# A change to a kernel

A Trainium2 kernel in raw Bass. Each change is traced through the code before it is run; then its result is given, and at the end why.

## The inputs

The reference program's inputs, by name, type and shape:

~~~text
x: float32 [1250, 512]
src: int32 [40000]
dst: int32 [40000]
edge_attr_20: float32 [40000, 20]
edge_attr_3: float32 [40000, 3]
edge_weight: float32 [40000]
L0_gnn_W1: float32 [512, 512]
L0_gnn_b1: float32 [512]
L0_gnn_W2: float32 [512, 512]
L0_gnn_b2: float32 [512]
L1_gnn_W_self1: float32 [512, 512]
L1_gnn_W_neigh1: float32 [512, 512]
L1_gnn_b1: float32 [512]
L1_gnn_W_self2: float32 [512, 512]
L1_gnn_W_neigh2: float32 [512, 512]
L1_gnn_b2: float32 [512]
L2_gnn_W: float32 [512, 512]
L2_gnn_bias: float32 [512]
L3_gnn_W_in2f_s: float32 [128, 128]
L3_gnn_W_in2f_v: float32 [128, 128]
L3_gnn_Wf1: float32 [20, 128]
L3_gnn_bf1: float32 [128]
L3_gnn_Wf2: float32 [128, 768]
L3_gnn_bf2: float32 [768]
L3_gnn_W1_s: float32 [256, 128]
L3_gnn_W1_v: float32 [256, 128]
L3_gnn_W2_s: float32 [128, 128]
L3_gnn_W2_v: float32 [128, 128]
~~~

## The kernel

This version passes the check below. Parts that the changes do not touch are left out, as marked.

~~~python
import math
from contextlib import ExitStack
import numpy as np
import concourse.bass as bass
from concourse import mybir
P = 128
N, D, E = 1250, 512, 40000
NT = (N + P - 1) // P
TAIL = N - (NT - 1) * P
KT = D // P
PIECES = [(0, 512), (512, 512), (1024, N - 1024)]
EP, EJ = 125, 320
# ... lines 13 to 60 left out
C_ONE, C_Y, C_R, C_SRC, C_DST = 20, 21, 24, 25, 26
ATT = 21
# ... lines 63 to 65 left out
MSG = 8 * P
Y0 = float(1.0 / np.sqrt(4.0 * np.pi))
Y1_SCALE = float(np.sqrt(3.0 / (4.0 * np.pi)))
EPS = 1e-5
# ... lines 70 to 74 left out
def build(nc, x, src, dst, edge_attr_20, edge_attr_3, edge_weight,
# ... lines 76 to 84 left out
    z_table = nc.dram_tensor("z_table", [N, D], f32, kind="Internal").ap()
    ctx = ExitStack()
    with ctx:
        def sb(name, shape, dt=f32):
            return ctx.enter_context(nc.sbuf_tensor(name, shape, dt))
        def sem(name):
            return ctx.enter_context(nc.semaphore(name))
        adj_t = sb("adj_t", [P, 2 * AW_COLS])
        adj = adj_t[:, :].rearrange("p (k n) -> p k n", k=2)
        with nc.sbuf_tensor("dense", [P, NT * D + 2 * KT * N], f32) as dense:
            pass
        dense_r = sb("dense_r", [P, NT * D + 2 * KT * N], f32r)
        xb = dense[:, 0:NT * D].rearrange("p (t n) -> p t n", t=NT)
        T1 = dense[:, NT * D:NT * D + KT * N].rearrange("p (k n) -> p k n", k=KT)
        T2 = dense[:, NT * D + KT * N:NT * D + 2 * KT * N].rearrange("p (k n) -> p k n", k=KT)
        xa_t = sb("xa", [P, NT * D])
        xa = xa_t[:, :].rearrange("p (t n) -> p t n", t=NT)
        wring = sb("wring", [P, 2, KT, D])
        shared = sb("shared", [P, N + D])
# ... lines 104 to 106 left out
        bias_sb = shared[:, N:N + D]
        iota = sb("iota", [P, P])
        ident = sb("ident", [P, P])
# ... lines 110 to 117 left out
        ybuf = sb("ybuf", [P, D])
# ... lines 119 to 126 left out
        b1col = sb("b1col", [P, KT])
# ... lines 128 to 173 left out
        assert KT * N <= 5000
        xT0 = adj_t[:, 0:KT * N].rearrange("p (k n) -> p k n", k=KT)
        at[0] = 0
        agg = carve(P, NT * MSG)
        zg = carve(P, 2 * GROUP * D).rearrange("p (s c n) -> p s c n", s=2, c=GROUP)
        recg = carve(P, 2 * GROUP * SRC_COLS).rearrange("p (s c w) -> p s c w", s=2, c=GROUP)
        side = carve(P, 2 * GROUP * SIDE).rearrange("p (s c w) -> p s c w", s=2, c=GROUP)
        dsti = carve(P, 2 * GROUP, i32).rearrange("p (s c) -> p s c", s=2)
        msg = carve(P, GROUP * (MSG + P)).rearrange("p (c n) -> p c n", c=GROUP)
        h32 = carve(P, D)
        att = carve(P, 2 * GROUP * PRODUCTS * ATT, bf16).rearrange("p (s c k w) -> p s c k w", s=2, c=GROUP, k=PRODUCTS)
        att_rest = carve(P, GROUP * ATT).rearrange("p (c w) -> p c w", c=GROUP)
        fT = carve(PRODUCTS * ATT, 2 * D, bf16).rearrange("p (s n) -> p s n", s=2)
        identb = carve(P, P, bf16)
        sp = carve(P, D)
        vy = carve(P, GROUP * P).rearrange("p (c n) -> p c n", c=GROUP)
        oh = carve(P, GROUP * P).rearrange("p (c n) -> p c n", c=GROUP)
        aT = carve(P, 2 * MSG).rearrange("p (s m n) -> p s m n", s=2, m=8)
        wf2_hi, wf2_lo = [dense_r[:, NT * D + 2 * N + k * D:NT * D + 2 * N + (k + 1) * D] for k in range(2)]
# ... lines 193 to 199 stand in the diff
        def wcarve(parts, n, dt=f32):
            words = n if dt != bf16 else n // 2
            v = wl[0:parts, wl_at[0]:wl_at[0] + words]
            wl_at[0] += words
            return v if dt == f32 else v.bitcast(dt)
        in_w = wcarve(P, 2 * P).rearrange("p (k n) -> p k n", k=2)
        w1s = wcarve(P, 2 * P).rearrange("p (k n) -> p k n", k=2)
        w1v = wcarve(P, 2 * P).rearrange("p (k n) -> p k n", k=2)
        w2sv = wcarve(P, 2 * P).rearrange("p (k n) -> p k n", k=2)
        wf1_f = wcarve(PRODUCTS * ATT, P)
        wf1_h = wcarve(PRODUCTS * ATT, P, bf16)
        wf1_sb = wcarve(PRODUCTS * ATT, P, bf16)
        part_w = wcarve(PRODUCTS * ATT, 4)
        wf2_sb = wcarve(P, D)
        bf2_f = wcarve(P, D)
        bf2_t = wcarve(P, D)
        bf2_lo = wcarve(P, D)
        half_t = wcarve(P, 1)
        stat = ybuf[:, 0:2 * NT].rearrange("p (k t) -> p k t", k=2)
        wf2_raw = T1[:, 0, 0:D]
        ps = [ctx.enter_context(nc.psum_tensor(f"ps{i}", [P, 512], f32)) for i in range(6)]
        ps67 = ctx.enter_context(nc.psum_tensor("ps67", [P, 1024], f32))
        bank = [ps[i][:, :] for i in range(6)] + [ps67[:, 0:512], ps67[:, 512:1024]]
        fT_bank = bank[0].bitcast(bf16)[0:PRODUCTS * ATT, 0:D]
# ... lines 224 to 253 left out
        var_ready, std_ready = sem("var_ready"), sem("std_ready")
# ... lines 255 to 265 left out
        blk_done, blk_added = sem("blk_done"), sem("blk_added")
        full = sem("full")
        done = {name: sem("done_" + name) for name, _ in STAGES}
        w_in = [sem(f"w_in{k}") for k in range(2)]
        bias_in, b1_in = sem("bias_in"), sem("b1_in")
        z_out = sem("z_out")
        l3w_in, l3w_ready = sem("l3w_in"), sem("l3w_ready")
        in_w_ready = sem("in_w_ready")
        rec_in = [sem(f"rec_in{k}") for k in range(2)]
        z_in = [[sem(f"z_in{s}{c}") for c in range(GROUP)] for s in range(2)]
        dsti_ready, att_step, side_ready = sem("dsti_ready"), sem("att_step"), sem("side_ready")
        fT_done, fT_ready, u_done, sp_ready, h_ready = sem("fT_done"), sem("fT_ready"), sem("u_done"), sem("sp_ready"), sem("h_ready")
        hi_ready, lo_ready = sem("hi_ready"), sem("lo_ready")
        sp_chain = sem("sp_chain")
        vy_first, vy_chain = sem("vy_first"), sem("vy_chain")
        oh_ready = sem("oh_ready")
        filt_done, msg_a, msg_ready, cmul_ready = sem("filt_done"), sem("msg_a"), sem("msg_ready"), sem("cmul_ready")
        scat_chunk = sem("scat_chunk")
# ... lines 284 to 290 stand in the diff
        class Chain:
            def __init__(self, eng, s):
                self.eng, self.s, self.n = eng, s, 0
            def __call__(self, ins):
                self.n += 1
                ins.then_inc(self.s, 1)
                self.eng.wait_ge(self.s, self.n)
        first = {}
        total = 0
        for name, count in STAGES:
            first[name] = total
            total += count
        place = [(name, k) for name, count in STAGES for k in range(count)]
        def rows_of(t):
            return P if t < NT - 1 else TAIL
        PAIR_SCATTERED = 16 * len(DMA_COLS) // 2
        SRC_STEPS = EJ // STAGED
        AB_IT = PAIR_CHUNKS // (2 * AB)
# ... lines 309 to 311 left out
        def _(sp_eng):
# ... lines 313 to 330 left out
            sp_eng.dma_start(xa[:, 0:NT - 1, :], x[0:(NT - 1) * P, :].rearrange("(t p) n -> p t n", p=P)).then_inc(x_in, 16)
            sp_eng.dma_start(xa[0:TAIL, NT - 1, :], x[(NT - 1) * P:N, :]).then_inc(x_in, 16)
# ... lines 333 to 368 left out
            loads = [(in_w[:, 0, :], w_in_s), (in_w[:, 1, :], w_in_v),
                     (w1s, w1_s.rearrange("(f k) c -> f k c", k=2)), (w1v, w1_v.rearrange("(f k) c -> f k c", k=2)),
                     (w2sv[:, 0, :], w2_s), (w2sv[:, 1, :], w2_v), (bf2_t, bf2[0:D].partition_broadcast(P)),
                     (wf2_raw, wf2[:, 0:D])]
# ... lines 373 to 378 left out
            def load_group(i, s):
                g = 2 * i + s
                if not isinstance(i, int) or i > 0:
                    wait_alone(sp_eng, att_step, 4 * (g - 1))
                    wait_alone(sp_eng, side_ready, g - 1)
                    wait_alone(sp_eng, dsti_ready, g - 1)
                for slot, c, n in items_of(g) if isinstance(g, int) else [(g, 0, GROUP)]:
                    at = sp_eng.value_load(src_at[0:1, ds(slot, 1)], min_val=0, max_val=EMPTY * SRC_COLS)
                    sp_eng.dma_start(recg[:, s, c:c + n, :].rearrange("p c w -> p (c w)"),
                                     tsrc[:, ds(at, n * SRC_COLS)]).then_inc(rec_in[s], 16)
            for k in range(3):
                sp_eng.wait_ge(src_scat[k], 16 * STAGED * len(range(k, SRC_STEPS, 3)))
            sp_eng.wait_ge(full, first["l2_agg"] + NT)
            sp_eng.wait_ge(done["slots"], 1)
            load_group(0, 0)
            load_group(0, 1)
            with sp_eng.Fori(1, LOOP_TO + 1) as i:
                load_group(i, 0)
# ... lines 397 to 402 stand in the diff
            link = Chain(pool, gchain)
            link(g.memset(window[:, :], 0.0))
            link(g.memset(window[:, LJ - 1:LJ], 1.0))
            link(g.memset(onesb, 1.0))
            link(g.memset(zeros_w, 0.0))
            link(g.iota(iota[:, :], [[1, P]], base=0, channel_multiplier=0, allow_small_or_imprecise_dtypes=True))
            link(g.iota(pcol[:, :], [[0, 1]], base=0, channel_multiplier=1, allow_small_or_imprecise_dtypes=True))
            link(g.iota(chunk_no, [[P, 4]], base=0, channel_multiplier=1, allow_small_or_imprecise_dtypes=True))
            link(g.tensor_scalar(ident[:, :], iota[:, :], pcol[:, :], None, ALU.is_equal))
            link(g.tensor_scalar(trib, iota[:, :], pcol[:, :], None, ALU.is_gt))
            for h in range(2):
                link(g.tensor_scalar(tri2[:, h * LJ:(h + 1) * LJ], iota[0:LJ, 0:LJ], pcol[0:LJ, :], None, ALU.is_gt))
                link(g.tensor_copy(ident2[h * LJ:(h + 1) * LJ, :], ident[h * LJ:(h + 1) * LJ, h * LJ:(h + 1) * LJ]))
            link(g.tensor_copy(iotab[:, :], iota[:, :]))
            for h in range(4):
                w = min(P, PAIR_CHUNKS - h * P)
                last = g.tensor_scalar(chunk_iota[:, h * P:h * P + w], iota[:, 0:w], float(h * P - PAIR_CHUNKS // 2), None, ALU.add)
                if h < 3:
# ... lines 421 to 425 left out
            g.memset(xa[:, NT - 1, :], 0.0).then_inc(x_in, 1)
# ... lines 427 to 458 left out
            def split(i, s):
# ... lines 460 to 466 left out
                g.tensor_tensor(att_rest, x, parts[:, :, 0, :], ALU.subtract).then_inc(att_step, 1)
# ... lines 468 to 470 left out
                g.tensor_tensor(parts[:, :, 5, :], att_rest, parts[:, :, 3, :], ALU.subtract).then_inc(att_step, 1)
# ... lines 472 to 488 left out
            def hidden_lo(i, s):
# ... lines 490 to 493 left out
                g.tensor_tensor(h_lo[:, s, :], h32, h_hi[:, s, :], ALU.subtract).then_inc(lo_ready, 1)
# ... lines 495 to 497 left out
                    split(i + 1, s)
                if one:
                    count = chunks_of(2 * i + s + 1)
                    gather(*nxt, 0)
                    gather(*nxt, 1)
                    hidden_lo(*nxt)
                    for c in range(2, count):
                        gather(*nxt, c)
            pool.wait_ge(full, first["l2_agg"] + NT)
            g.memset(agg, 0.0).then_inc(agg_zero, 1)
            split(0, 0)
            split(0, 1)
            for c in range(GROUP):
                gather(0, 0, c)
            hidden_lo(0, 0)
            group(0, 0)
            group(0, 1)
            with pool.Fori(1, LOOP_TO) as i:
                group(i, 0)
# ... lines 517 to 522 stand in the diff
            def bank_for(name, k):
                n = first[name] + k
                if n >= NB:
                    before, kb = place[n - NB]
                    pe.wait_ge(done[before], kb + 1)
                return bank[n % NB]
            def agg_T(name, feats, ready, k_of):
                for m in range(KT):
                    for q, (c0, w) in enumerate(PIECES):
                        b = bank_for(name, m * 3 + q)
                        for t in range(NT):
                            if m == 0 and q == 0 and ready is not None:
                                pe.wait_ge(ready, t + 1)
                            last = mm(b[:, 0:w], feats[:, t, m * P:(m + 1) * P], adj[:, k_of, t * N + c0:t * N + c0 + w],
                                      start=t == 0, stop=t == NT - 1)
                        last.then_inc(full, 1)
            def transposed(name, feats, ready):
                for t in range(NT):
                    b, r = bank_for(name, t), rows_of(t)
                    if ready is not None:
                        pe.wait_ge(ready, t + 1)
                    for m in range(KT):
                        last = nc.tensor.transpose(b[:, m * P:m * P + r], feats[0:r, t, m * P:(m + 1) * P], ident[0:r, 0:r])
                    last.then_inc(full, 1)
            def rows_product(name, parts):
                for t in range(NT):
                    b, r = bank_for(name, t), rows_of(t)
                    for a, (lhs, w) in enumerate(parts):
                        for k in range(KT):
                            last = mm(b[0:r, :], lhs[:, k, t * P:t * P + r], w[:, k, :], start=a == 0 and k == 0,
                                      stop=a == len(parts) - 1 and k == KT - 1)
                    last.then_inc(full, 1)
            bases = [[bank[1], bank[2]], [bank[1]]]
            totals = [bank[3][:, 0:NT * NT], bank[1][:, P:P + NT]]
            counts = [bank[0], bank[3]]
            fields = [bank[6], bank[7], bank[0], bank[0], bank[0]]
# ... lines 559 to 562 left out
            def count_pairs():
                B = BUCKETS[PAIR]
                W = HALF_B * B
                for t in range(BLOCKS_J):
                    b, c0 = counts[t // HALF_B], t % HALF_B * B
                    if t % HALF_B == 0:
                        mm(b[0:LJ, 0:W], zeros_w[0:EP, 0:LJ], zeros_w[0:EP, 0:W], start=True, stop=False)
                    pe.wait_ge(ind_ready[PAIR], t + 1)
                    for j in range(LJ):
                        mm(b[0:LJ, c0:c0 + B], window[0:EP, LJ - 1 - j:2 * LJ - 1 - j], ind[PAIR][:, t * LJ + j, :], start=False, stop=False)
                    if t % HALF_B == HALF_B - 1:
                        mm(b[0:LJ, 0:W], zeros_w[0:EP, 0:LJ], zeros_w[0:EP, 0:W], start=False, stop=True).then_inc(cnt_done[PAIR], 1)
            def column_bases(s):
                B = BUCKETS[s]
                pe.wait_ge(cnt_sb_ready[s], 2 - s)
                for t in range(BLOCKS_J):
                    for t2 in range(t + 1):
                        lhs = tri2[:, :] if t2 == t else onesb[0:LJ, 0:2 * LJ]
                        mm(at_block(s, t)[0:2 * LJ, :], lhs, cnt_sb[s][:, t2 * B:(t2 + 1) * B], start=t2 == 0, stop=t2 == t)
                for t in range(BLOCKS_J):
                    last = mm(totals[s], onesb[0:LJ, :], cnt_sb[s][:, t * B:(t + 1) * B], start=t == 0, stop=t == BLOCKS_J - 1)
                last.then_inc(base_done[s], 1)
            def pair_places(n):
                B = BUCKETS[PAIR]
                b, t, j = bank[4 + n % 2], n * STEP // LJ, n * STEP % LJ
                if n >= 2:
                    pe.wait_ge(pos_read[PAIR], n - 1)
                mm(b[0:EP, 0:STEP * B], trib[0:EP, 0:EP], ind[PAIR][:, n * STEP:(n + 1) * STEP, :].rearrange("p a b -> p (a b)"), start=True, stop=False)
                for c in range(STEP):
                    col = ident2[:, j + c:j + c + 1].to_broadcast([2 * LJ, EP])
                    last = mm(b[0:EP, c * B:(c + 1) * B], col, base_parts[0:2 * LJ, t * B:(t + 1) * B], start=False, stop=c == STEP - 1)
                last.then_inc(pos_done[PAIR], 1)
            def src_places(t):
                b = bank[4 + t % 2]
                if t >= 2:
                    pe.wait_ge(pos_read[SRC], t - 1)
                mm(b[0:EP, 0:LJ * NT], trib[0:EP, 0:EP], ind[SRC][:, t * LJ:(t + 1) * LJ, :].rearrange("p a b -> p (a b)"), start=True, stop=False)
                pe.wait_ge(mask_made, t + 1)
                mm(b[0:EP, 0:LJ * NT], onesb[0:2 * LJ, 0:EP], base_mask[:, t % 2, :, :].rearrange("p j b -> p (j b)"), start=False, stop=True).then_inc(pos_done[SRC], 1)
            def chunk_places():
                tiles = math.ceil(PAIR_CHUNKS / P)
                pe.wait_ge(offs_ready, tiles)
                for t in range(tiles):
                    last = mm(bank[3][0:1, t * P:(t + 1) * P], offcol[:, t:t + 1], ident[:, :], start=True, stop=True)
                last.then_inc(off_done, 1)
            def permute(count):
                for q in range(turned[0], min(turned[0] + count, len(PERM_COLS))):
# ... lines 610 to 612 left out
                    for k in range(FIELDS):
                        last = mm(fields[k][:, 0:PAIR_CHUNKS], scaled[0:EP, r, k, :], oh_hi[0:EP, r, :],
# ... lines 615 to 617 left out
            def x_transposed(t):
                b, r = bank[2], rows_of(t)
# ... lines 620 to 623 left out
                for m in range(KT):
                    last = nc.tensor.transpose(b[:, m * P:m * P + r], xa[0:r, t, m * P:(m + 1) * P], ident[0:r, 0:r])
                last.then_inc(full, 1)
            def x_up(t):
                b, r = bank[3], rows_of(t)
# ... lines 629 to 633 left out
                for k in range(KT):
                    last = mm(b[0:r, :], xT0[:, k, t * P:t * P + r], wring[:, 0, k, :], start=k == 0, stop=k == KT - 1)
# ... lines 636 to 659 left out
            def blocks(i, h):
                for c in range(h * AB, (h + 1) * AB):
# ... lines 662 to 665 left out
                    mm(bank[c][:, 0:P], sel_b[:, c, 0, :], sel_b[:, c, 1, :], start=True, stop=True)
                    mm(bank[c][:, P:2 * P], sel_f[:, c, 0, :], sel_f[:, c, 1, :], start=True, stop=True).then_inc(blk_done, 1)
# ... lines 668 to 675 left out
            agg_T("l0_agg", xa, None, 0)
# ... lines 677 to 679 left out
            transposed("l1_xT", xa, done["l0_down"])
            for q, (c0, w) in enumerate(PIECES):
# ... lines 682 to 684 left out
                mm(b[:, 0:w], ones_f[:, :], rdeg[:, c0:c0 + w], start=True, stop=True).then_inc(full, 1)
            b = bank_for("slots", 0)
            pe.wait_ge(slots_ready, 1)
            for k in range(2):
                last = mm(b[0:1, k * P:(k + 1) * P], slots[:, k:k + 1], ident[:, :], start=True, stop=True)
            last.then_inc(full, 1)
            pe.wait_ge(loops_out, 1)
            agg_T("l1a_agg", xa, None, 0)
# ... lines 693 to 696 left out
            rows_product("l1a_out", [(T2, w0), (T1, w1)])
# ... lines 698 to 703 left out
            rows_product("l1b_out", [(T2, w0), (T1, w1)])
            transposed("l2_xT", xa, done["l1b_out"])
# ... lines 706 to 709 left out
            for t in range(NT):
                b, r = bank_for("l2_agg", t), rows_of(t)
                for k in range(NT):
                    last = mm(b[0:r, :], adj[0:rows_of(k), 1, k * N + t * P:k * N + t * P + r], xb[0:rows_of(k), k, :],
                              start=k == 0, stop=k == NT - 1)
                last.then_inc(full, 1)
            for t in range(NT):
                b, r = bank_for("l3_xT", t), rows_of(t)
                pe.wait_ge(done["l2_agg"], t + 1)
                for m in range(KT):
                    part = xa[0:r, t, 0:P] if m == 0 else xa[0:r, t, P + m - 1:D:3]
                    last = nc.tensor.transpose(b[:, m * P:m * P + r], part, ident[0:r, 0:r])
                last.then_inc(full, 1)
            pe.wait_ge(in_w_ready, 1)
            for t in range(NT):
                b, r = bank_for("l3_z", t), rows_of(t)
                pe.wait_ge(done["l3_xT"], t + 1)
                for m in range(KT):
                    last = mm(b[0:r, m * P:(m + 1) * P], T2[:, m, t * P:t * P + r], in_w[:, 0 if m == 0 else 1, :], start=True, stop=True)
                last.then_inc(full, 1)
            bU, bW = bank[1], bank[2:2 + GROUP]
# ... lines 731 to 738 left out
            def filter_in(i, s):
# ... lines 740 to 743 left out
                mm(bU, wf1_sb, fT[:, s, :], start=True, stop=True).then_inc(u_done, 1)
            def filter_out(i, s, c):
# ... lines 746 to 752 left out
                mm(bW[c], h_hi[:, s, e], wf2_hi, start=True, stop=False)
                mm(bW[c], h_hi[:, s, e], wf2_lo, start=False, stop=False)
                mm(bW[c], h_lo[:, s, e], wf2_hi, start=False, stop=False)
                mm(bW[c], ones_r, bf2_r, start=False, stop=True).then_inc(filt_done, 1)
            def scatter(i, s, c):
# ... lines 758 to 767 left out
                for h in range(2):
                    last = mm(bank[6 + h], oh[:, c, :], msg[:, c, h * D:(h + 1) * D], start=c == c0, stop=c == c0 + count - 1)
                last.then_inc(scat_chunk, 1)
            def group(i, s, one=True, two=True):
                nxt = (i, 1) if s == 0 else (i + 1, 0)
                count = chunks_of(2 * i + s)
                alone = isinstance(i, int) and 2 * i + s >= FOURS
                if count > 2:
                    filter_out(i, s, 2)
                scatter(i, s, 0)
                if two:
                    attrs_T(i + 1, s)
                if count > 3:
                    filter_out(i, s, 3)
                scatter(i, s, 1)
                if two:
                    filter_in(i + 1, s)
                for c in range(2, count):
                    if one and alone:
                        filter_out(*nxt, c - 2)
                    scatter(i, s, c)
                    if one and not alone:
# ... lines 790 to 798 stand in the diff
            group(0, 1)
            with pe.Fori(1, LOOP_TO) as i:
                group(i, 0)
                group(i, 1)
            for g in range(2 * LOOP_TO, GROUPS):
                group(g // 2, g % 2, one=g + 1 < GROUPS, two=g + 2 < GROUPS)
            pe.wait_ge(agg_added, items_before(GROUPS))
            tbank = [(bank[0], bank[1]), (bank[4], bank[5])]
            svbank, obank = (bank[2], bank[6]), (bank[3], bank[7])
            def sums_T(t):
                s = t % 2
                if t >= 2:
                    pe.wait_ge(aT_ready, 2 * (t - 1))
                for m in range(8):
                    col = t * MSG + m * P
                    last = nc.tensor.transpose(tbank[s][m // 4][:, (m % 4) * P:(m % 4) * P + P], agg[:, col:col + P], ident[:, :])
                last.then_inc(t_done, 1)
            def mixed(t):
                s = t % 2
                pe.wait_ge(aT_ready, 2 * (t + 1))
# ... lines 819 to 837 stand in the diff
                    sums_T(t + 1)
                mixed(t)
                if t:
                    outputs(t - 1)
            outputs(NT - 1)
        @block.scalar
        def _(act):
            A = nc.scalar.activation
            link = Chain(act, achain)
            act.dma_start(weight_f, edge_weight.rearrange("(p j) -> p j", p=EP)).then_inc(weight_in, 16)
            for h in range(2):
                act.wait_ge(attr_in, 16 * (h + 1))
                A(rec0[:, h * (EJ // 2):(h + 1) * (EJ // 2), 0:20], attr_half, ACT.Copy).then_inc(attr_used, 1)
            act.wait_ge(attr_used, 2)
            act.wait_ge(weight_in, 16)
            A(rec0[:, :, C_R:C_R + 1], weight_f.unsqueeze(2), ACT.Copy).then_inc(recs_ready, 1)
            def taken(name, k):
                act.wait_ge(full, first[name] + k + 1)
                return bank[(first[name] + k) % NB]
            def copies_T(name, to=T2):
                for t in range(NT):
                    r = rows_of(t)
                    A(to[:, :, t * P:t * P + r], taken(name, t).rearrange("p (k n) -> p k n", k=KT)[:, :, 0:r], ACT.Copy).then_inc(done[name], 1)
            scaled_to = [0]
            def scale(count):
                for q in range(scaled_to[0], min(scaled_to[0] + count, len(PERM_COLS))):
# ... lines 864 to 871 left out
                    for k in range(2 if q >= LATE else 0, FIELDS):
                        last = A(scaled[0:EP, r, k, :], oh_lo[0:EP, r, :], ACT.Copy, scale=by[k])
# ... lines 874 to 876 left out
            A(tmp_f, tmp_f, ACT.Sqrt).then_inc(norm_ready, 1)
            scale(EJ // STEP - PERM_FROM + PERM_LAG + 5)
            for t in range(NT + 1):
                if t < NT:
                    r = rows_of(t)
                    act.wait_ge(full, first["l0_xT"] + 2 * t + (t == 0))
                    A(xT0[:, :, t * P:t * P + r], bank[2].rearrange("p (k n) -> p k n", k=KT)[:, :, 0:r], ACT.Copy).then_inc(done["l0_xT"], 1)
                    scale(2)
                if t:
                    r = rows_of(t - 1)
                    act.wait_ge(full, first["l0_xT"] + 2 * t + (t < NT))
                    A(xa[0:r, t - 1, :], bank[3][0:r, :], ACT.Copy).then_inc(done["l0_up"], 1)
                scale(2)
            scale(len(PERM_COLS))
            def sel_w(i, h):
                for c in range(h * AB, (h + 1) * AB):
                    n = i * (2 * AB) + c
                    act.wait_ge(sel_ready, n + 1)
                    A(sel_f[:, c, 0, :], sel_b[:, c, 0, :], ACT.Copy)
                    A(sel_f[:, c, 1, :], sel_b[:, c, 1, :], ACT.Copy, scale=dense[:, ds(n * PAIR_COLS + (PAIR_AT + 2), 1)]).then_inc(selw_ready, 1)
# ... lines 897 to 902 left out
            for m in range(KT):
                for q, (c0, w) in enumerate(PIECES):
                    A(T2[:, m, c0:c0 + w], taken("l0_agg", m * 3 + q)[:, 0:w], ACT.Relu, bias=b1col[:, m:m + 1]).then_inc(done["l0_agg"], 1)
            def roots(a):
                for t in range(NT):
                    r = rows_of(t)
                    act.wait_ge(var_ready, a * NT + t + 1)
                    A(lnt[0:r, 8:9], lnt[0:r, 8:9], ACT.Sqrt).then_inc(std_ready, 1)
# ... lines 911 to 915 left out
            for t in range(NT):
                r = rows_of(t)
                A(xb[0:r, t, :], taken("l2_h", t)[0:r, :], ACT.Copy).then_inc(done["l2_h"], 1)
            roots(2)
            copies_T("l3_xT")
            for t in range(NT):
                r = rows_of(t)
                A(xb[0:r, t, :], taken("l3_z", t)[0:r, :], ACT.Copy).then_inc(done["l3_z"], 1)
                act.wait_ge(done["l3_z"], t + 1)
                act.dma_start(z_table[t * P:t * P + r, :], xb[0:r, t, :]).then_inc(z_out, 16)
            def attrs(i, s):
# ... lines 927 to 930 left out
                A(fT[:, s, :], fT_bank, ACT.Copy).then_inc(fT_ready, 1)
            def softplus_exp(i, s):
# ... lines 933 to 936 left out
                A(sp, bank[1], ACT.Abs).then_inc(sp_chain, 1)
                act.wait_ge(sp_chain, 2 * gi + 1)
                A(sp, sp, ACT.Exp, scale=-1.0).then_inc(sp_chain, 1)
            def softplus_log(i, s):
                gi = 2 * i + s
                act.wait_ge(sp_chain, 2 * gi + 2)
                A(sp, sp, ACT.Ln, scale=0.5, bias=half_t).then_inc(sp_ready, 1)
            def c_part(i, s, c):
# ... lines 945 to 948 left out
                for k in range(3):
                    last = A(msg[:, c, (2 + k) * P:(3 + k) * P], msg[:, c, MSG:MSG + P], ACT.Copy,
                             scale=side[:, s, c, C_Y - ATT + k:C_Y - ATT + k + 1])
                last.then_inc(cmul_ready, 1)
            def hidden_hi(i, s):
# ... lines 954 to 957 left out
                A(h_hi[:, s, :], h32, ACT.Copy).then_inc(hi_ready, 1)
            def first_vy(i, s, c):
# ... lines 960 to 965 left out
                A(vy[:, c, :], zg[:, s, c, P:2 * P], ACT.Copy, scale=side[:, s, c, C_Y - ATT:C_Y - ATT + 1]).then_inc(vy_first, 1)
            def group(i, s, one=True, two=True):
# ... lines 968 to 971 left out
                if count > 2:
                    first_vy(i, s, 2)
                c_part(i, s, 1)
                if one:
                    hidden_hi(*nxt)
                if two:
                    attrs(i + 1, s)
                if count > 3:
                    first_vy(i, s, 3)
                if count > 2:
                    c_part(i, s, 2)
                if two:
                    softplus_exp(i + 1, s)
                if one:
                    first_vy(*nxt, 0)
                if count > 3:
                    c_part(i, s, 3)
                if two:
# ... lines 990 to 999 stand in the diff
            first_vy(0, 0, 0)
            group(0, 0)
            group(0, 1)
            with act.Fori(1, LOOP_TO) as i:
                group(i, 0)
                group(i, 1)
            for g in range(2 * LOOP_TO, GROUPS):
                group(g // 2, g % 2, one=g + 1 < GROUPS, two=g + 2 < GROUPS)
            def sums(t):
# ... lines 1009 to 1017 stand in the diff
                if t + 1 < NT:
# ... lines 1019 to 1038 stand in the diff
            link = Chain(dve, chain)
            dve.wait_ge(edges_in, 32)
            for a, tile_f, t in ((src_i, src_tile, tmp_i), (dst_i, dst_tile, tmp2_i)):
                link(v.tensor_scalar(t, a, 7, None, ALU.arith_shift_right))
                link(v.tensor_copy(tile_f, t))
            link(v.scalar_tensor_tensor(pair_key, src_tile, float(NT), dst_tile, ALU.mult, ALU.add))
            dve.wait_ge(consts, 1)
            def indicators(s, t0, t1):
                j, w, B = slice(t0 * LJ, t1 * LJ), (t1 - t0) * LJ, BUCKETS[s]
                v.tensor_tensor(ind[s][:, j, :], keys[s][:, j].unsqueeze(2).to_broadcast([EP, w, B]),
                                iota[0:EP, 0:B].unsqueeze(1).to_broadcast([EP, w, B]), ALU.is_equal).then_inc(ind_ready[s], 1)
            def bucket_starts(s):
                B, q = BUCKETS[s], 7
                W = BLOCKS_J * B
                total = bank[3][:, 0:B] if s == PAIR else bank[1][:, P:P + B]
                if s == PAIR:
                    link(v.memset(step_w, float(P)))
                    link(v.memset(step_w[:, NT - 1:B:NT], float(N - (NT - 1) * P)))
                    link(v.memset(step_w[:, B - 1:B], 0.0))
# ... lines 1058 to 1062 left out
                link(v.tensor_tensor(start_c[:, 0:B], end_c[:, 0:B], nch_f[:, 0:B], ALU.subtract))
# ... lines 1064 to 1068 left out
                halves = [bank[1], bank[2]] if s == PAIR else [bank[1]]
# ... lines 1070 to 1076 left out
                v.tensor_tensor(base_parts[0:LJ, 0:W], base_i[0:LJ, 0:W], rest[0:LJ, 0:W], ALU.subtract).then_inc(base_ready[s], 1)
# ... lines 1078 to 1083 left out
            def places(s, n, L):
# ... lines 1085 to 1089 left out
                v.tensor_tensor(pv, bank[4 + n % 2][0:EP, 0:L * B],
# ... lines 1091 to 1119 left out
            def loop_block(t):
                r, c0 = rows_of(t), t * N + t * P
                return adj[0:r, 0, c0:c0 + r], ident[0:r, 0:r]
# ... lines 1123 to 1130 left out
            for h in range(2):
                dve.wait_ge(cnt_done[PAIR], h + 1)
                w = HALF_B * BUCKETS[PAIR]
                v.tensor_copy(cnt_sb[PAIR][:, h * w:(h + 1) * w], (bank[0], bank[3])[h][0:LJ, 0:w]).then_inc(cnt_sb_ready[PAIR], 1)
# ... lines 1135 to 1151 left out
            link(v.tensor_tensor(tmp_f, weight_f, w_part[:, 0, :], ALU.subtract))
            link(v.tensor_copy(w_half, tmp_f))
            link(v.tensor_copy(w_part[:, 1, :], w_half))
            v.tensor_tensor(w_part[:, 2, :], tmp_f, w_part[:, 1, :], ALU.subtract).then_inc(w_parts_ready, 1)
# ... lines 1156 to 1166 left out
            for n in range(EJ // STEP):
                if n == LJ // STEP:
                    dve.wait_ge(norm_ready, 1)
                    link(v.reciprocal(tmp_f, tmp_f))
# ... lines 1171 to 1181 left out
            v.tensor_copy(pair_offs, bank[3][0:1, 0:4 * P]).then_inc(offs_out, 1)
# ... lines 1183 to 1209 left out
            for k in range(3):
                v.scalar_tensor_tensor(pair_sb[:, :, k:k + 1], pair_sb[:, :, k:k + 1], -1.0 if k < 2 else 0.0,
                                       (bank[6], bank[7], bank[0])[k][:, 0:PAIR_CHUNKS].unsqueeze(2), ALU.add, ALU.add).then_inc(pair_merged, 1)
# ... lines 1213 to 1219 left out
            def half(i, h, first=False, last=False):
# ... lines 1221 to 1231 left out
                for k in range(AB):
                    if not first:
# ... lines 1234 to 1238 left out
                        v.tensor_tensor(a, a, bank[h * AB + k][:, 0:2 * P].rearrange("p (k n) -> p k n", k=2), ALU.add).then_inc(blk_added, 1)
# ... lines 1240 to 1252 left out
            def taken(name, k):
                dve.wait_ge(full, first[name] + k + 1)
                return bank[(first[name] + k) % NB]
            norms = [0]
            def normalise(y, o, r):
# ... lines 1258 to 1260 left out
                v.tensor_scalar(lnt[0:r, 8:9], lnt[0:r, 7:8], EPS, None, ALU.add).then_inc(var_ready, 1)
                dve.wait_ge(std_ready, norms[0])
                link(v.reciprocal(lnt[0:r, 8:9], lnt[0:r, 8:9]))
                return v.tensor_scalar(o, y, lnt[0:r, 6:7], lnt[0:r, 8:9], ALU.subtract, ALU.mult)
            def residual(name, loaded, relu, old=xa):
                dve.wait_ge(bias_in, loaded)
                for t in range(NT):
                    r = rows_of(t)
# ... lines 1269 to 1276 left out
                    normalise(y, xa[0:r, t, :], r).then_inc(done[name], 1)
            def scaled_T(name):
                for m in range(KT):
                    for q, (c0, w) in enumerate(PIECES):
                        v.tensor_tensor(T1[:, m, c0:c0 + w], taken(name, m * 3 + q)[:, 0:w], rdeg[:, c0:c0 + w], ALU.mult).then_inc(done[name], 1)
            def item_table():
# ... lines 1283 to 1288 left out
                for k, (size, count, at) in enumerate(LISTS):
# ... lines 1290 to 1294 left out
                    link(v.tensor_tensor(below, upto, items, ALU.subtract))
                    link(v.tensor_scalar(high[:, a], upto, float(count), float(at), ALU.min, ALU.add))
                    link(v.tensor_scalar(low[:, a], below, float(count), float(at), ALU.min, ALU.add))
                    link(v.tensor_tensor(taken_n, high[:, a], low[:, a], ALU.subtract))
# ... lines 1299 to 1320 left out
            for t in range(NT):
                a, i = loop_block(t)
                last = v.tensor_tensor(a, a, i, ALU.subtract)
# ... lines 1324 to 1326 left out
            for q, (c0, w) in enumerate(PIECES):
                link(v.tensor_scalar(rdeg[:, c0:c0 + w], taken("deg", q)[:, 0:w], -1.0, 1.0, ALU.add, ALU.max))
                v.reciprocal(rdeg[:, c0:c0 + w], rdeg[:, c0:c0 + w]).then_inc(done["deg"], 1)
# ... lines 1330 to 1336 left out
            for t in range(NT):
                r = rows_of(t)
# ... lines 1339 to 1349 left out
            link(v.tensor_scalar(w1s[:, 0, :], w1s[:, 0, :], c * Y0, None, ALU.mult))
            link(v.tensor_scalar(w1s[:, 1, :], w1s[:, 1, :], c * 3 ** -0.5, None, ALU.mult))
            link(v.tensor_scalar(w1v[:, 0, :], w1v[:, 0, :], c, None, ALU.mult))
            link(v.tensor_scalar(w1v[:, 1, :], w1v[:, 1, :], c * Y0, None, ALU.mult))
            link(v.tensor_scalar(w2sv, w2sv, P ** -0.5, None, ALU.mult))
# ... lines 1355 to 1359 left out
            link(v.tensor_copy(identb, ident[:, :]))
# ... lines 1361 to 1366 left out
            link(v.scalar_tensor_tensor(wf1_f, wf1_h, part_w[:, 0:1], wf1_f, ALU.mult, ALU.subtract))
            link(v.tensor_copy(wf1_h, wf1_f))
            link(v.scalar_tensor_tensor(wf1_sb, wf1_h, part_w[:, 2:3], wf1_f, ALU.mult, ALU.subtract))
            deinterleave(wf2_sb, wf2_raw)
            link(v.tensor_copy(wf2_hi, wf2_sb))
            link(v.tensor_tensor(wf2_lo, wf2_sb, wf2_hi, ALU.subtract))
# ... lines 1373 to 1375 left out
            link(v.tensor_tensor(bf2_lo, bf2_f, bf2_r, ALU.subtract))
            link(v.tensor_scalar(bf2_lo, bf2_lo, ident[:, 1:2], None, ALU.mult))
            link(v.scalar_tensor_tensor(bf2_r, bf2_r, ident[:, 0:1], bf2_lo, ALU.mult, ALU.add))
            v.memset(stat, 1.0).then_inc(l3w_ready, 1)
            dve.wait_ge(l3w_ready, 2)
            def hidden(i, s):
# ... lines 1382 to 1386 left out
                v.scalar_tensor_tensor(h32, bank[1], 0.0, sp, ALU.max, ALU.add).then_inc(h_ready, 1)
# ... lines 1388 to 1395 left out
            def messages(i, s, c, nxt=None):
                n = GROUP * (2 * i + s) + c
                b = bank[2 + c]
# ... lines 1399 to 1428 left out
            def group(i, s, head=False, tail=False):
                g = 2 * i + s
                ends = {c0 + n: k for k, (_, c0, n) in enumerate(items_of(g))} if isinstance(g, int) else {}
                for c in range(chunks_of(g)):
                    one_hot(i, s, c)
                    messages(i, s, c, nxt=(i if s == 0 else i + 1, 1 - s) if c == 1 and not tail else None)
                    if c == 0 and not head:
                        add_sums(g - 1, len(items_of(g - 1)) - 1 if isinstance(g, int) else 0)
                    if c in ends:
                        add_sums(g, ends[c])
            hidden(0, 0)
            group(0, 0, head=True)
            group(0, 1)
            with dve.Fori(1, LOOP_TO) as i:
                group(i, 0)
                group(i, 1)
            for g in range(2 * LOOP_TO, GROUPS):
                group(g // 2, g % 2, tail=g + 1 == GROUPS)
# ... lines 1447 to 1453 stand in the diff
                dve.wait_ge(o_done, t + 1)
                y, o = xa[0:r, t, :], bank[3 + 4 * s]
                link(v.tensor_tensor(y[:, 0:P], o[0:r, 0:P], y[:, 0:P], ALU.add))
                yv = y[:, P:D].rearrange("p (d i) -> p i d", i=3)
                v.tensor_tensor(yv, o[0:r, P:D].rearrange("p (i d) -> p i d", i=3), yv, ALU.add).then_inc(o_read, 1)
# ... lines 1459 to 1476 stand in the diff
           L3_gnn_W1_s, L3_gnn_W1_v, L3_gnn_W2_s, L3_gnn_W2_v):
    import concourse.bacc as _bacc
    from concourse.bass_utils import run_bass_kernel_spmd as _run
    given = dict(x=x, src=src, dst=dst, edge_attr_20=edge_attr_20, edge_attr_3=edge_attr_3, edge_weight=edge_weight,
                 l0_w1=L0_gnn_W1, l0_b1=L0_gnn_b1, l0_w2=L0_gnn_W2, l0_b2=L0_gnn_b2,
                 l1_ws1=L1_gnn_W_self1, l1_wn1=L1_gnn_W_neigh1, l1_b1=L1_gnn_b1,
                 l1_ws2=L1_gnn_W_self2, l1_wn2=L1_gnn_W_neigh2, l1_b2=L1_gnn_b2,
                 l2_w=L2_gnn_W, l2_b=L2_gnn_bias, w_in_s=L3_gnn_W_in2f_s, w_in_v=L3_gnn_W_in2f_v,
                 wf1=L3_gnn_Wf1, bf1=L3_gnn_bf1, wf2=L3_gnn_Wf2, bf2=L3_gnn_bf2,
                 w1_s=L3_gnn_W1_s, w1_v=L3_gnn_W1_v, w2_s=L3_gnn_W2_s, w2_v=L3_gnn_W2_v)
    nc = _bacc.Bacc("TRN2", target_bir_lowering=False, num_devices=1)
    arrays, aps = {}, {}
    for name, a in given.items():
        a = np.ascontiguousarray(a)
        arrays["in_" + name] = a
        aps[name] = nc.dram_tensor("in_" + name, a.shape, mybir.dt.from_np(a.dtype), kind="ExternalInput").ap()
    aps["out"] = nc.dram_tensor("out_x", (N, D), mybir.dt.float32, kind="ExternalOutput").ap()
    build(nc, **aps)
    r = _run(nc, [arrays], core_ids=[0])
    return r.results[0]["out_x"]
~~~

## The check

Each version is built for the chip and then run in the instruction-level simulator with its race detector on. The run must end, and the outputs must be finite and agree with the reference within bounds. A version can fail by a data race, a semaphore race, a deadlock, NaN or inf, wrong values, a read of memory that it has not written, or a refusal by the build. The simulator fills memory that was never written with NaN and refuses most reads of bytes that still belong to an earlier tile. The race detector takes semaphore waits and drains, with what follows from them, as order. Queue order serves between TensorE's matmuls and transposes, except in the row-tile case below; on another engine it does not order a compute instruction's write after an earlier compute instruction's read, whatever the distance. It also counts as data races, when nothing orders them, two engines on one PSUM bank and 32-partition quadrant, reads included; two matmuls from different row tiles of one tiling mode into one bank and quadrant; and two Pool instructions in which different Q7 cores both read or both write the same 16 partitions, the cores being counted from each operand's start partition. A wait on an engine's compute instruction covers its earlier compute instructions. Most reads of SBUF or PSUM bytes last written under another tensor's name are refused, padding included.

## Change 1, to the kernel above

~~~diff
--- before.py
+++ after.py
@@ -193,7 +193,9 @@
         h_hi, h_lo = [dense_r[:, NT * D + KT * N + 2 * k * D:NT * D + KT * N + 2 * (k + 1) * D].rearrange("p (s n) -> p s n", s=2) for k in range(2)]
         ones_r = dense_r[:, NT * D + 3 * N:NT * D + 3 * N + P]
         bf2_r = dense_r[:, NT * D + 3 * N + P:NT * D + 3 * N + P + D]
-        svT = T1[:, 1, 0:2 * D].rearrange("p (s n) -> p s n", s=2)
+        svT = T1[:, 1, 0:2 * P].rearrange("p (s n) -> p s n", s=2)
+        w1vT = aT[:, 0, 0:2, :]
+        rstd, rtmp = [T1[:, 1, 2 * P + 16 * k:2 * P + 16 * k + NT] for k in range(2)]
         assert at[0] <= 2 * AW_COLS
         wl = wring[:, :, :, :].rearrange("p a b c -> p (a b c)")
         wl_at = [0]
@@ -284,7 +286,8 @@
         agg_added = sem("agg_added")
         agg_zero = sem("agg_zero")
         t_done, aT_ready, sv_done, svT_ready, o_done, o_read = sem("t_done"), sem("aT_ready"), sem("sv_done"), sem("svT_ready"), sem("o_done"), sem("o_read")
-        act_sv = sem("act_sv")
+        act_sv, v_done, guessed = sem("act_sv"), sem("v_done"), sem("guessed")
+        wT_done, wT_copied, w12_done, w12_ready = sem("wT_done"), sem("wT_copied"), sem("w12_done"), sem("w12_ready")
         y_ready, out_done = sem("y_ready"), sem("out_done")
         def wait_alone(eng, s, value):
             eng.wait_ge(s, value).then_inc(tick, 1)
@@ -397,6 +400,10 @@
                 load_group(i, 1)
             for g in range(2 * LOOP_TO + 2, GROUPS):
                 load_group(g // 2, g % 2)
+            for t in range(NT):
+                sp_eng.wait_ge(y_ready, t + 1)
+                sp_eng.dma_start(out[t * P:t * P + rows_of(t), :], xa[0:rows_of(t), t, :]).then_inc(out_done, 16)
+            sp_eng.wait_ge(out_done, 16 * NT)
         @block.gpsimd
         def _(pool):
             g = nc.gpsimd
@@ -517,6 +524,13 @@
                 group(i, 1)
             for k in range(2 * LOOP_TO, GROUPS):
                 group(k // 2, k % 2, one=k + 1 < GROUPS, two=k + 2 < GROUPS)
+            for t in range(NT - 2):
+                pool.wait_ge(guessed, t + 1)
+                r, w = rstd[:, t:t + 1], rtmp[:, t:t + 1]
+                link(g.tensor_tensor(w, r, r, ALU.mult))
+                link(g.tensor_tensor(w, w, stat[:, 1, t:t + 1], ALU.mult))
+                link(g.tensor_scalar(w, w, -0.5, 1.5, ALU.mult, ALU.add))
+                g.tensor_tensor(r, r, w, ALU.mult).then_inc(std_ready, 1)
         @block.tensor
         def _(pe):
             mm = nc.tensor.matmul
@@ -790,9 +804,17 @@
                         filter_out(*nxt, c - 2)
             pe.wait_ge(done["l3_z"], NT)
             pe.wait_ge(l3w_ready, 2)
+            for k in range(2):
+                last = nc.tensor.transpose(bank[6][:, k * P:(k + 1) * P], w1v[:, k, :], ident[:, :])
+            last.then_inc(wT_done, 1)
             for s in range(2):
                 attrs_T(0, s)
                 filter_in(0, s)
+            pe.wait_ge(wT_copied, 1)
+            for k in range(2):
+                last = mm(bank[7][:, k * P:(k + 1) * P], w1vT[:, k, :], w2sv[:, 1, :], start=True, stop=True)
+            last.then_inc(w12_done, 1)
+            pe.wait_ge(w12_ready, 1)
             filter_out(0, 0, 0)
             filter_out(0, 0, 1)
             group(0, 0)
@@ -819,19 +841,18 @@
                 if t >= 2:
                     pe.wait_ge(svT_ready, t - 1)
                 for k in range(2):
-                    mm(svbank[s][:, 0:P], w1s[:, k, :], aT[:, s, k, :], start=k == 0, stop=k == 1)
-                for k in range(2):
-                    last = mm(svbank[s][:, P:D], w1v[:, k, :], aT[:, s, 2 + 3 * k:5 + 3 * k, :].rearrange("p m n -> p (m n)"),
-                              start=k == 0, stop=k == 1)
+                    last = mm(svbank[s][:, 0:P], w1s[:, k, :], aT[:, s, k, :], start=k == 0, stop=k == 1)
                 last.then_inc(sv_done, 1)
+                if t >= 2:
+                    pe.wait_ge(o_read, t - 1)
+                for m in range(3):
+                    for k in range(2):
+                        last = mm(obank[s][:, (1 + m) * P:(2 + m) * P], aT[:, s, 2 + 3 * k + m, :], w1v[:, k, :], start=k == 0, stop=k == 1)
+                last.then_inc(v_done, 1)
             def outputs(t):
                 s = t % 2
                 pe.wait_ge(svT_ready, t + 1)
-                if t >= 2:
-                    pe.wait_ge(o_read, t - 1)
-                for m in range(KT):
-                    last = mm(obank[s][:, m * P:(m + 1) * P], svT[:, s, m * P:(m + 1) * P], w2sv[:, 0 if m == 0 else 1, :], start=True, stop=True)
-                last.then_inc(o_done, 1)
+                mm(obank[s][:, 0:P], svT[:, s, :], w2sv[:, 0, :], start=True, stop=True).then_inc(o_done, 1)
             sums_T(0)
             for t in range(NT):
                 if t + 1 < NT:
@@ -990,10 +1011,14 @@
                     softplus_log(i + 1, s)
             act.wait_ge(l3w_ready, 2)
             nc.scalar.preload_act_table_set("natural_log_exp_and_others")
+            act.wait_ge(wT_done, 1)
+            A(w1vT, bank[6][:, 0:2 * P].rearrange("p (k n) -> p k n", k=2), ACT.Copy).then_inc(wT_copied, 1)
             attrs(0, 0)
             softplus_exp(0, 0)
             softplus_log(0, 0)
             attrs(0, 1)
+            act.wait_ge(w12_done, 1)
+            A(w1v, bank[7][:, 0:2 * P].rearrange("p (k n) -> p k n", k=2), ACT.Copy).then_inc(w12_ready, 1)
             hidden_hi(0, 0)
             softplus_exp(0, 1)
             softplus_log(0, 1)
@@ -1009,9 +1034,17 @@
                 s = t % 2
                 act.wait_ge(t_done, t + 1)
                 if t >= 2:
-                    act.wait_ge(sv_done, t - 1)
+                    act.wait_ge(v_done, t - 1)
                 for h in range(2):
                     A(aT[:, s, 4 * h:4 * h + 4, :].rearrange("p m n -> p (m n)"), bank[4 * s + h], ACT.Copy).then_inc(aT_ready, 1)
+            def root(t):
+                r = rows_of(t)
+                act.wait_ge(var_ready, 3 * NT + t + 1)
+                if t < NT - 2:
+                    link(A(rstd[0:r, t:t + 1], stat[0:r, 1, t:t + 1], ACT.Ln))
+                    A(rstd[0:r, t:t + 1], rstd[0:r, t:t + 1], ACT.Exp, scale=-0.5).then_inc(guessed, 1)
+                else:
+                    A(rstd[0:r, t:t + 1], stat[0:r, 1, t:t + 1], ACT.Sqrt).then_inc(std_ready, 1)
             sums(0)
             for t in range(NT):
                 s = t % 2
@@ -1019,20 +1052,16 @@
                     sums(t + 1)
                 act.wait_ge(sv_done, t + 1)
                 if t >= 2:
-                    act.wait_ge(o_done, t - 1)
                     act.wait_ge(svT_ready, t - 1)
                 sv = bank[2 + 4 * s]
-                A(svT[:, s, P:D], sv[:, P:D], ACT.Copy).then_inc(act_sv, 1)
                 spt = sp[:, s * P:(s + 1) * P]
                 link(A(spt, sv[:, 0:P], ACT.Abs))
                 link(A(spt, spt, ACT.Exp, scale=-1.0))
                 A(spt, spt, ACT.Ln, scale=0.5, bias=half_t).then_inc(act_sv, 1)
-            act.wait_ge(var_ready, 3 * NT + 1)
-            A(stat[:, 1, :], stat[:, 1, :], ACT.Sqrt).then_inc(std_ready, 1)
-            for t in range(NT):
-                act.wait_ge(y_ready, t + 1)
-                act.dma_start(out[t * P:t * P + rows_of(t), :], xa[0:rows_of(t), t, :]).then_inc(out_done, 16)
-            act.wait_ge(out_done, 16 * NT)
+                if t >= 2:
+                    root(t - 2)
+            root(NT - 2)
+            root(NT - 1)
         @block.vector
         def _(dve):
             v = nc.vector
@@ -1447,7 +1476,9 @@
             add_sums(GROUPS - 1, len(items_of(GROUPS - 1)) - 1)
             def activated(t):
                 s = t % 2
-                dve.wait_ge(act_sv, 2 * t + 2)
+                dve.wait_ge(act_sv, t + 1)
+                if t >= 2:
+                    dve.wait_ge(o_done, t - 1)
                 v.scalar_tensor_tensor(svT[:, s, 0:P], bank[2 + 4 * s][:, 0:P], 0.0, sp[:, s * P:(s + 1) * P], ALU.max, ALU.add).then_inc(svT_ready, 1)
             def finish(t):
                 s, r = t % 2, rows_of(t)
@@ -1459,18 +1490,22 @@
                 dve.wait_ge(o_read, t + 1)
                 link(v.bn_stats(lnt[0:r, 0:6], y))
                 link(v.bn_aggr(stat[0:r, :, t], lnt[0:r, 0:6]))
+                v.tensor_scalar(stat[0:r, 1, t:t + 1], stat[0:r, 1, t:t + 1], EPS, None, ALU.add).then_inc(var_ready, 1)
+            def normalised(t):
+                r = rows_of(t)
+                y = xa[0:r, t, :]
+                dve.wait_ge(std_ready, 3 * NT + t + 1)
+                if t >= NT - 2:
+                    link(v.reciprocal(rstd[0:r, t:t + 1], rstd[0:r, t:t + 1]))
+                v.tensor_scalar(y, y, stat[0:r, 0, t:t + 1], rstd[0:r, t:t + 1], ALU.subtract, ALU.mult).then_inc(y_ready, 1)
             activated(0)
             for t in range(NT):
                 if t + 1 < NT:
                     activated(t + 1)
                 finish(t)
-            v.tensor_scalar(stat[:, 1, :], stat[:, 1, :], EPS, None, ALU.add).then_inc(var_ready, 1)
-            dve.wait_ge(std_ready, 3 * NT + 1)
-            link(v.reciprocal(stat[:, 1, :], stat[:, 1, :]))
-            for t in range(NT):
-                y = xa[0:rows_of(t), t, :]
-                r = rows_of(t)
-                v.tensor_scalar(y, y, stat[0:r, 0, t:t + 1], stat[0:r, 1, t:t + 1], ALU.subtract, ALU.mult).then_inc(y_ready, 1)
+                if t:
+                    normalised(t - 1)
+            normalised(NT - 1)
 def kernel(x, src, dst, edge_attr_20, edge_attr_3, edge_weight, L0_gnn_W1, L0_gnn_b1, L0_gnn_W2, L0_gnn_b2,
            L1_gnn_W_self1, L1_gnn_W_neigh1, L1_gnn_b1, L1_gnn_W_self2, L1_gnn_W_neigh2, L1_gnn_b2,
            L2_gnn_W, L2_gnn_bias, L3_gnn_W_in2f_s, L3_gnn_W_in2f_v, L3_gnn_Wf1, L3_gnn_bf1, L3_gnn_Wf2, L3_gnn_bf2,
~~~

### Trace

1. Hunks in order.
   - svT shrinks to T1[:,1,0:256]. w1vT aliases aT[:,0,0:2]. rstd and rtmp are at T1[:,1,256:] and 272.
   - New semaphores are v_done, guessed, wT_done, wT_copied, w12_done and w12_ready.
   - SP takes the output DMAs.
   - Pool gains a refinement loop for t = 0..7 that increments std_ready.
   - PE transposes w1v into bank 6, multiplies into bank 7 and waits for w12_ready.
   - mixed/outputs: the vector part goes straight into obank columns P:D.
   - ACT copies w1vT and w1v. It gains root(t), and sums waits on v_done.
   - DVE: activated and normalised take new waits, and normalisation is per tile.

2. Space in T1. N = 1250, so T1[:,1] has 1250 columns. svT ends at 256, rstd is 256..265 and rtmp is 272..281. wf2_hi/lo start at NT*D + 2*N, the next k, and wf2_raw is k = 0. Nothing overlaps. T1 and svT are both under the name dense. The first write to rstd is ACT's `A(rstd[0:r, t:t + 1], ...)`. The first write to rtmp is Pool's `w = r*r`. Both precede any read.

3. Does w1vT collide with aT or adj? PE's transposes follow `pe.wait_ge(done["l3_z"], NT)`, after its own adj reads, and ACT writes w1vT only after wT_done. The later writer sums(0) is ACT itself, which has already waited for w12_done, so PE's reads of w1vT are finished. PE waits l3w_ready 2 before reading w1v and w2sv, and DVE scales both before its increment. The transpose is fp32 into fp32 PSUM, which is legal.

4. Algebra. w1vT[c,f] as lhsT against w2sv[c,o] gives W1v_k·W2v as [f,o]. ACT stores that in w1v. The product aT (as lhsT) times w1v gives [n,o], the shape that finish reads in o[:,P:D]. The scaling is already in both factors. Values agree up to rounding.

5. Banks 6 and 7 at the start. ACT reads bank 6 while PE writes banks 0 and 1. PE writes bank 7 after wT_copied. ACT reads bank 7 while PE stands at `pe.wait_ge(w12_ready, 1)`. The scatters into 6 and 7 come later.

6. Could this prologue hang? ACT order is w1vT copy, attrs(0,0), softplus(0,0), attrs(0,1), then w12_done. PE order is wT_done, attrs_T and filter_in twice, then the product. filter_in(0,1) needs bank 1 free, which softplus(0,0) and DVE hidden(0,0) deliver before ACT's new wait. The exact waits in lines 740-743 are left out; the printed order shows no cycle.

7. obank across tiles. mixed(t) for t ≥ 2 waits o_read t-1, so finish(t-2) has read that bank. First use of bank 3 or 7 follows `pe.wait_ge(agg_added, ...)`. Each m pair starts and ends before the next start, and a start clears bits rather than data. outputs(t) later writes columns 0:P with start=True, leaving the vector data intact. DVE reads after o_done t+1, and that PE instruction comes after mixed(t).

8. svT and sp. activated(t) waits act_sv t+1, one increment per tile now, and for t ≥ 2 o_done t-1, so outputs(t-2) has read the slot. ACT rewrites sp after svT_ready t-1. aT is rewritten after v_done t-1, whose matmuls come after the sv ones on PE. These close.

9. Cycle check in the tail, middle t = 4. DVE runs activated(5), finish(4), normalised(3). normalised(3) needs Pool's tile 3, hence root(3) in ACT trip 5. That trip needs sv_done 6 from mixed(5). PE's sv part needs svT_ready 4, and its previous trip needs o_read 3 from finish(2). All were issued earlier on DVE. root(3) waits var_ready 34, given by finish(3). No cycle. At the end, root(8) and root(9) need only finish(8) and finish(9).

10. Pool loop. Each step is linked by gchain, and column t of rtmp is fresh per trip, so no write follows an unordered read. Rows are 128 for t ≤ 7. The operands are SBUF, legal for Pool. stat[:,1,t] is final through var_ready, then guessed. Other gchain increments in left-out lines cannot be checked.

11. std_ready now has two producers: Pool for t = 0..7 and ACT for t = 8, 9. Base is 3*NT = 30. What orders ACT's increment after Pool's last one? DVE in trip t = 8 runs activated(9), finish(8), normalised(7). finish(8) raises var_ready to 39. Then normalised(7) waits `std_ready, 3 * NT + t + 1` = 38.

12. State at that wait: normalised(6) has passed with 37, so Pool's tiles 0..6 are in. ACT in trip 9 runs root(7), which raises guessed to 8, then leaves the loop for root(8). That waits var_ready 39, already possible, and issues Sqrt with `.then_inc(std_ready, 1)`. Pool's tile 7 meanwhile has four chained operations. No ACT wait names Pool's result. The 38th increment can therefore be Pool's tile 7 or ACT's tile 8.

13. If ACT's arrives first, normalised(7) reads rstd[:,7] while Pool still multiplies it in place. The Sqrt may be slowed by a table load, since `natural_log_exp_and_others` was active, but timing is not order. Earlier waits are not exposed: for t ≤ 6, finish(8) has not been issued. For t = 8 the wait is 39, and finish(9) precedes it, so ACT's second increment can likewise stand in for Pool's.

14. SP output. y_ready t+1 follows the DVE write of y, out_done totals 160, and each tile has its own rows. SP's loop is after its loads, whose waits are already satisfied. No fault.

15. Weighing: the prologue, banks and tail have closing waits. The std_ready wait at 38 can be met by increments of two unordered engines, on every schedule as a matter of structure. The accompanying data overlap on rstd[:,7] occurs only if ACT wins. The forecast is a semaphore race on std_ready, with the data race on rstd behind it.

Verdict before the run: it fails with a semaphore race (chance of passing: 10 in 100).

### Result

The version failed with a semaphore race.

~~~text
SemaphoreRace: Activation (I-9315) increments semaphore 153:std_ready from 38 to 39 and is not ordered after DVE (I-13333)'s wait for it >= 38, which can be met by Pool (I-2981) (incremented it to 38) and also by this update: on hardware the wait may pass after either.
~~~

## Trying a fix

Steps 11 to 13 found this fault. DVE (I-13333) is `normalised(7)` waiting for 38; Pool (I-2981) is tile 7, and Activation (I-9315), 38 to 39, the Sqrt of `root(8)`. Pool's results need a count of their own, leaving `std_ready` to Activation; this also separates the wait for 39.

~~~diff
--- before.py
+++ after.py
@@ -288,4 +288,5 @@
         t_done, aT_ready, sv_done, svT_ready, o_done, o_read = sem("t_done"), sem("aT_ready"), sem("sv_done"), sem("svT_ready"), sem("o_done"), sem("o_read")
         act_sv, v_done, guessed = sem("act_sv"), sem("v_done"), sem("guessed")
+        newton_done = sem("newton_done")
         wT_done, wT_copied, w12_done, w12_ready = sem("wT_done"), sem("wT_copied"), sem("w12_done"), sem("w12_ready")
         y_ready, out_done = sem("y_ready"), sem("out_done")
@@ -531,5 +532,5 @@
                 link(g.tensor_tensor(w, w, stat[:, 1, t:t + 1], ALU.mult))
                 link(g.tensor_scalar(w, w, -0.5, 1.5, ALU.mult, ALU.add))
-                g.tensor_tensor(r, r, w, ALU.mult).then_inc(std_ready, 1)
+                g.tensor_tensor(r, r, w, ALU.mult).then_inc(newton_done, 1)
         @block.tensor
         def _(pe):
@@ -1495,6 +1496,8 @@
                 r = rows_of(t)
                 y = xa[0:r, t, :]
-                dve.wait_ge(std_ready, 3 * NT + t + 1)
-                if t >= NT - 2:
+                if t < NT - 2:
+                    dve.wait_ge(newton_done, t + 1)
+                else:
+                    dve.wait_ge(std_ready, 3 * NT + t - (NT - 2) + 1)
                     link(v.reciprocal(rstd[0:r, t:t + 1], rstd[0:r, t:t + 1]))
                 v.tensor_scalar(y, y, stat[0:r, 0, t:t + 1], rstd[0:r, t:t + 1], ALU.subtract, ALU.mult).then_inc(y_ready, 1)
~~~

`newton_done` counts 1 to 8 from Pool alone, so `normalised(7)` cannot pass before tile 7 is refined. `std_ready` goes from 30 to 31 and 32 by Activation alone, matching the waits for tiles 8 and 9. Each later increment follows the earlier counted ones of its producer. The new risks are one more semaphore and a fault hidden in the tail or in left-out uses of `gchain`; the printed waits show none, so a pass is likely. Chance of passing: 86 in 100.

The patched version passed the check.

The run confirms that the fault is gone and no second one shows in the check; the patched version was not run on a chip. The patch cures the fault by giving Pool's results a count of their own. It keeps the refinement, the per-tile normalisation and the overlap, at the price of one semaphore. The forecast's doubt about left-out uses of `gchain` did not come true. The printed code shows no other place to mend.

## Why change 1 failed

The rule comes from the message and the race detector's reading of a count: where every increment is 1, as here, one that a wait did not count must be ordered after that wait, or after the increments that the wait counted. ACT's Sqrt for tile 8 is ordered after neither.

Before the change these lines were safe because ACT was the one producer: after the base of 30 it issued a single Sqrt over all of `stat[:, 1, :]`, and DVE waited for exactly that one, at 31.

A chip has the same hole. The Trainium skill, on its page "Trainium Architecture — The Big Picture", states that engines run in parallel and synchronise only through semaphores, so DVE could read `rstd[:, 7]` before Pool's last multiply. The cost would probably be a less accurate scale for tile 7, and ACT may seldom win; neither was run.

The trace in hindsight. Steps 11 and 12 decided it, and they hold. The message confirms the three engines and the wait; it does not name `var_ready`, whose 39 comes from the code.

Step 13's further point also recounts: at the wait for 39, seven Pool increments and two from ACT make 30 + 9 = 39. The data overlap on `rstd[:, 7]` that it names was not reported; the patched version removes it, since `newton_done` must reach 8 first.

Step 6 (prologue) and step 10 (other `gchain` increments) leaned on left-out lines. The patched version keeps that code and passes, which settles both for the check, as it does the tail's cycle question in step 9.

To carry over. When a change moves part of a semaphore's increments to another engine, take each wait on that semaphore and ask of every increment it does not count whether that increment is ordered after the wait, or after the increments that the wait counted. If it is ordered after neither, and every increment is 1 as here, the count no longer says whose work is finished.
